# Letting the query/key scratch stores of the attention projection drain into the softmax stage, with the SBUF rearrangement this needs, and a narrower gather source in the combine stage

A Trainium2 kernel in raw Bass, reviewed for correctness before it was run.

## The reference

~~~python
import numpy as np
import jax
import jax.numpy as jnp
def _softmax(x, axis=-1):
    return jax.nn.softmax(x, axis=axis)
def _gelu(x):
    return jax.nn.gelu(x, approximate=True)
def _silu(x):
    return jax.nn.silu(x)
def _sigmoid(x):
    return jax.nn.sigmoid(x)
def _layernorm(x, axis=-1, eps=1e-05):
    m = jnp.mean(x, axis=axis, keepdims=True)
    v = jnp.var(x, axis=axis, keepdims=True)
    return (x - m) / jnp.sqrt(v + eps)
def _scatter_add(tgt, idx, src, axis=0):
    return tgt.at[idx].add(src)
def _segment_sum(src, seg, n):
    return jax.ops.segment_sum(src, seg, n)
kernel_name = 'mk_macaron_d1_jaxref_r8_fdc018'
def setup_inputs(seed: int=0):
    np.random.seed(seed)
    _w = jnp.asarray
    def _L0_attn_setup():
        import jax, jax.numpy as jnp
        import numpy as np
        D_MODEL = 256
        N_HEADS = 16
        HEAD_DIM = D_MODEL // N_HEADS
        key = jax.random.key(seed)
        ks = jax.random.split(key, 5)
        b, l, d = (2, 256, D_MODEL)
        x = jax.random.normal(ks[0], (b, l, d), dtype=jnp.float32)
        s_qkv = 1.0 / np.sqrt(d)
        W_qkv = jax.random.uniform(ks[1], (3 * d, d), dtype=jnp.float32, minval=-s_qkv, maxval=s_qkv)
        b_qkv = jax.random.uniform(ks[2], (3 * d,), dtype=jnp.float32, minval=-s_qkv, maxval=s_qkv)
        W_out = jax.random.uniform(ks[3], (d, d), dtype=jnp.float32, minval=-s_qkv, maxval=s_qkv)
        b_out = jax.random.uniform(ks[4], (d,), dtype=jnp.float32, minval=-s_qkv, maxval=s_qkv)
        return {'x': x, 'W_qkv': W_qkv, 'b_qkv': b_qkv, 'W_out': W_out, 'b_out': b_out}
    _L0_attn_in = _L0_attn_setup()
    def _L0_ffn_setup():
        import jax, jax.numpy as jnp
        import numpy as np
        HIDDEN = 256
        N_EXPERTS = 8
        N_SHARED = 2
        TOP_K = 2
        MOE_FF = 176
        SHARED_FF = N_SHARED * MOE_FF
        SCALE = 2.5
        BATCH, SEQ = (2, 128)
        key = jax.random.key(seed)
        ks = jax.random.split(key, 8)
        s = 0.02
        return {'hidden_states': jax.random.normal(ks[0], (BATCH, SEQ, HIDDEN), jnp.float32), 'gate_w': jax.random.normal(ks[1], (N_EXPERTS, HIDDEN), jnp.float32) * s, 'shared_wg': jax.random.normal(ks[2], (SHARED_FF, HIDDEN), jnp.float32) * s, 'shared_wu': jax.random.normal(ks[3], (SHARED_FF, HIDDEN), jnp.float32) * s, 'shared_wd': jax.random.normal(ks[4], (HIDDEN, SHARED_FF), jnp.float32) * s, 'exp_wg': jax.random.normal(ks[5], (N_EXPERTS, MOE_FF, HIDDEN), jnp.float32) * s, 'exp_wu': jax.random.normal(ks[6], (N_EXPERTS, MOE_FF, HIDDEN), jnp.float32) * s, 'exp_wd': jax.random.normal(ks[7], (N_EXPERTS, HIDDEN, MOE_FF), jnp.float32) * s}
    _L0_ffn_in = _L0_ffn_setup()
    _d = {'L0_attn_x': _L0_attn_in['x'], 'L0_attn_W_qkv': _L0_attn_in['W_qkv'], 'L0_attn_b_qkv': _L0_attn_in['b_qkv'], 'L0_attn_W_out': _L0_attn_in['W_out'], 'L0_attn_b_out': _L0_attn_in['b_out'], 'L0_ffn_gate_w': _L0_ffn_in['gate_w'], 'L0_ffn_shared_wg': _L0_ffn_in['shared_wg'], 'L0_ffn_shared_wu': _L0_ffn_in['shared_wu'], 'L0_ffn_shared_wd': _L0_ffn_in['shared_wd'], 'L0_ffn_exp_wg': _L0_ffn_in['exp_wg'], 'L0_ffn_exp_wu': _L0_ffn_in['exp_wu'], 'L0_ffn_exp_wd': _L0_ffn_in['exp_wd']}
    _x0 = _d['L0_attn_x']
    _d['L0_attn_x'] = jax.random.normal(jax.random.fold_in(jax.random.key(seed), 1), (4, 1024, 256), dtype=_x0.dtype)
    del _x0
    return _d
def reference(L0_attn_x, L0_attn_W_qkv, L0_attn_b_qkv, L0_attn_W_out, L0_attn_b_out, L0_ffn_gate_w, L0_ffn_shared_wg, L0_ffn_shared_wu, L0_ffn_shared_wd, L0_ffn_exp_wg, L0_ffn_exp_wu, L0_ffn_exp_wd):
    def _L0_attn_ref(x, W_qkv, b_qkv, W_out, b_out):
        import jax, jax.numpy as jnp
        import numpy as np
        D_MODEL = 256
        N_HEADS = 16
        HEAD_DIM = D_MODEL // N_HEADS
        b, l, d = x.shape
        h, e = (N_HEADS, HEAD_DIM)
        qkv = x @ W_qkv.T + b_qkv
        q, k, v = jnp.split(qkv, 3, axis=-1)
        q = q.reshape(b, l, h, e)
        k = k.reshape(b, l, h, e)
        v = v.reshape(b, l, h, e)
        scale = 1.0 / jnp.sqrt(jnp.float32(e))
        scores = jnp.einsum('bqhe,bkhe->bhqk', q, k) * scale
        causal = jnp.tril(jnp.ones((l, l), dtype=bool))
        scores = jnp.where(causal[None, None], scores, -jnp.inf)
        attn = jax.nn.softmax(scores, axis=-1)
        out = jnp.einsum('bhqk,bkhe->bqhe', attn, v)
        out = out.reshape(b, l, d)
        out = out @ W_out.T + b_out
        return out
    def _L0_ffn_ref(hidden_states, gate_w, shared_wg, shared_wu, shared_wd, exp_wg, exp_wu, exp_wd):
        import jax, jax.numpy as jnp
        import numpy as np
        HIDDEN = 256
        N_EXPERTS = 8
        N_SHARED = 2
        TOP_K = 2
        MOE_FF = 176
        SHARED_FF = N_SHARED * MOE_FF
        SCALE = 2.5
        BATCH, SEQ = (2, 128)
        B, S, D = hidden_states.shape
        T = B * S
        xf = hidden_states.reshape(T, D)
        scores = jax.nn.sigmoid(xf @ gate_w.T)
        topk_w, topk_idx = jax.lax.top_k(scores, TOP_K)
        topk_w = topk_w / (topk_w.sum(axis=-1, keepdims=True) + 1e-20)
        topk_w = topk_w * SCALE
        shared_out = jax.nn.silu(xf @ shared_wg.T) * (xf @ shared_wu.T) @ shared_wd.T
        h = jax.nn.silu(jnp.einsum('td,efd->etf', xf, exp_wg)) * jnp.einsum('td,efd->etf', xf, exp_wu)
        all_out = jnp.einsum('etf,edf->etd', h, exp_wd)
        picked = all_out[topk_idx, jnp.arange(T)[:, None]]
        routed_out = (topk_w[..., None] * picked).sum(axis=1)
        return (shared_out + routed_out).reshape(B, S, D)
    x = L0_attn_x
    x = x + 0.5 * _L0_ffn_ref(_layernorm(x, axis=-1), L0_ffn_gate_w, L0_ffn_shared_wg, L0_ffn_shared_wu, L0_ffn_shared_wd, L0_ffn_exp_wg, L0_ffn_exp_wu, L0_ffn_exp_wd)
    x = x + _L0_attn_ref(_layernorm(x, axis=-1), L0_attn_W_qkv, L0_attn_b_qkv, L0_attn_W_out, L0_attn_b_out)
    x = x + 0.5 * _L0_ffn_ref(_layernorm(x, axis=-1), L0_ffn_gate_w, L0_ffn_shared_wg, L0_ffn_shared_wu, L0_ffn_shared_wd, L0_ffn_exp_wg, L0_ffn_exp_wu, L0_ffn_exp_wd)
    return x
_drawn_inputs = setup_inputs
def setup_inputs(seed=0):
    import zlib
    import numpy as np
    out = dict(_drawn_inputs(seed))
    spreads = {}
    factors = {'L0_ffn_shared_wg': 2.873,
     'L0_ffn_shared_wu': 2.839,
     'L0_ffn_shared_wd': 2.84,
     'L0_ffn_gate_w': 3.099,
     'L0_ffn_exp_wg': 2.689}
    for name, (base, spread) in spreads.items():
        noise = np.random.default_rng([zlib.crc32(name.encode()), seed]).standard_normal(out[name].shape)
        drawn = base * np.exp(spread * noise) if base else spread * noise
        out[name] = jnp.asarray(drawn.astype(out[name].dtype))
    for name, factor in factors.items():
        out[name] = (out[name] * factor).astype(out[name].dtype)
    return out
~~~

## The kernel before

This version passed the check below.

Parts that the change does not touch are left out, as marked.

~~~python
from contextlib import ExitStack
import concourse.bass as bass
from concourse import mybir
ALU = mybir.AluOpType
ACT = mybir.ActivationFunctionType
AX = mybir.AxisListType
F32 = mybir.dt.float32
F32R = mybir.dt.float32r
BF16 = mybir.dt.bfloat16
F16 = mybir.dt.float16
I32 = mybir.dt.int32
U32 = mybir.dt.uint32
ds = bass.ds
P = 128
TOP_K = 2
PARTS = 3
ROUTED_SCALE = 2.5
HALF = 0.5
EPS = 1e-5
def steps(eng, total, unroll):
    for n in range(unroll):
        yield n, n
# ... lines 23 to 33 left out
def semaphores(nc, stack, tag):
# ... lines 35 to 38 left out
    def sem(name):
        made.append(nc.alloc_semaphore(f"{tag}_{name}"))
# ... lines 41 to 64 left out
def feed_forward(nc, tag, S, X, ST, MV, ident, w_up, w_down, w_shared, gate, xn_dram, y_dram, out_dram):
    D, NT, NS, FF, E, NJ = S.D, S.NT, S.NS, S.FF, S.E, S.NJ
    with ExitStack() as ctx:
        def sb(name, shape, dt=F32):
            return ctx.enter_context(nc.sbuf_tensor(f"{tag}_{name}", shape, dt))
        HF = NS * FF
        WU = [sb("WUh", [P, 2, 2, HF], F32R), sb("WUl", [P, 2, 2, HF], F32R)]
        WS = [sb("WSh", [P, 3, D], F32R), sb("WSl", [P, 3, D], F32R)]
        RSTD = sb("RSTD", [P, NT])
        OFF = sb("OFF", [P, NT])
        W12 = sb("W12", [P, TOP_K, NT])
        slots_u = sb("slots_u", [P, TOP_K, NT], U32)
        with ExitStack() as inner:
            W = inner.enter_context(nc.sbuf_tensor(f"{tag}_W", [P, E, S.BLOCK], F32R))
            tok_u = inner.enter_context(nc.sbuf_tensor(f"{tag}_tok_u", [P, NJ], U32))
            unit_i = inner.enter_context(nc.sbuf_tensor(f"{tag}_unit_i", [P, NJ], I32))
# ... lines 81 to 84 left out
def front_stage(nc, tag, S, X, ST, MV, ident, w_up, w_down, w_shared, gate, xn_dram,
                W, WU, WS, RSTD, OFF, W12, slots_u, tok_u, unit_i):
    D, NT, NS, FF, E, NJ = S.D, S.NT, S.NS, S.FF, S.E, S.NJ
    FA, FB = S.FA, S.FB
    NG = NT * TOP_K
    NW = NT // 4
    HF = NS * FF
    CHUNKS = [(at, min(P, HF - at)) for at in range(0, HF, P)]
    HC = len(CHUNKS)
    CH = NG // 8
    NF = S.FRONT
    assert NW == E == 8 and HC == 3 and NF == 2
    XBLOCK = E - NF
    RING = 3
    with ExitStack() as c1:
        sem = semaphores(nc, c1, f"{tag}1")
        def sb(name, shape, dt=F32):
            return c1.enter_context(nc.sbuf_tensor(f"{tag}1_{name}", shape, dt))
        def ps(name, shape):
            return c1.enter_context(nc.psum_tensor(f"{tag}1_{name}", shape, F32))
        RAWS = sb("RAWS", [P, 4 * HF + HC * D])
        RAW = sb("RAW", [P, 2 * (4 * FF + 2 * D)])
        XT = sb("XT", [P, 2, 2 * 2 * 4 * P], F32R)
        XN = sb("XN", [P, 2, 4, D])
        GW = sb("GW", [P, 2, E])
        GWhl = sb("GWhl", [P, 2, 2 * E], F32R)
        GWh0 = sb("GWh0", [P, 2, 2 * E], F32R)
        LT = sb("LT", [P, 2, 4 * P])
        ADD = sb("ADD", [2 * E, E])
        H = sb("H", [P, 2, 4 * P])
        hs = [sb("hh", [P, NF, HC, 4 * P], F32R), sb("hl", [P, NF, HC, 4 * P], F32R)]
        SEL = sb("SEL", [P, E, NT], BF16)
        M12 = sb("M12", [P, TOP_K, NT])
        PMAX = sb("PMAX", [P, NT])
        DEN = sb("DEN", [P, NT])
# ... lines 120 to 124 left out
        CNT = sb("CNT", [P, E])
        CNTi = sb("CNTi", [P, E], I32)
        NTI = sb("NTI", [P, E])
        CT = sb("CT", [P, E])
        BASE = sb("BASE", [P, E])
        RF = sb("RF", [P, NG, 2], F16)
        TF = sb("TF", [P, NG, 2], F16)
# ... lines 132 to 137 left out
        EN = E * NT
# ... lines 139 to 142 left out
        CUM, EXC, SLOT = [taken(RAWS, n * EN, EN).rearrange("p (e t) -> p e t", e=E) for n in range(4, 7)]
        PRE = taken(RAWS, 7 * EN, EN)
        TOT = taken(XN2, 0, EN)
        OH = taken(XN2, EN, TOP_K * EN).rearrange("p (k t e) -> p k t e", k=TOP_K, e=E)
        GE = taken(XN2, 3 * EN, NJ * E).rearrange("p (j e) -> p j e", e=E)
        TSEL = taken(XN2, 3 * EN + NJ * E, CH * NJ).bitcast(F16).rearrange("p (b g j) -> p b g j", b=2, g=CH)
        LT2 = LT[:, :, :].rearrange("p k n -> p (k n)")
        EQT = taken(LT2, 0, CH * NJ).bitcast(F16).rearrange("p (b g j) -> p b g j", b=2, g=CH)
        SL = taken(LT2, CH * NJ, NG).rearrange("p (k t) -> p k t", k=TOP_K)
        SLi = taken(LT2, CH * NJ + NG, NG).bitcast(I32).rearrange("p (k t) -> p k t", k=TOP_K)
        Ri, Ti = [taken(LT2, CH * NJ + n * NG, NG).bitcast(I32) for n in (2, 3)]
        UF = taken(LT2, CH * NJ + 4 * NG, NJ)
        RSEL = H[:, :, :].rearrange("p b n -> p (b n)").bitcast(F16).rearrange("p (b g r) -> p b g r", b=2, g=CH)
# ... lines 156 to 207 left out
        RA, RB = 4 * FF, 4 * FF + D
        SHARED_IN = 16 * (2 * NS + HC)
        EXPERT_IN = 16 * 3
# ... lines 211 to 282 left out
        def _(act):
# ... lines 284 to 293 left out
            def keep_xn(q):
                act.wait_ge(xn_ready, 4 * q + 4)
                act.dma_start(xn_dram[q * 4 * P:(q + 1) * 4 * P, :].rearrange("(i p) d -> p i d", p=P),
                              XN[:, q % 2, :, :]).then_inc(xn_out[q % 2], 16)
            def copy_logits(q):
                act.wait_ge(lt_done, q + 1)
# ... lines 300 to 366 left out
        def _(dve):
# ... lines 368 to 380 left out
            def aggregate(h):
# ... lines 382 to 384 left out
                nc.vector.tensor_scalar(RSTD[:, h * NT // 2:(h + 1) * NT // 2], MV[:, h * NT // 2:(h + 1) * NT // 2, 1],
                                        EPS, None, ALU.add).then_inc(rstd_in, 1)
            def invert(h):
                dve.wait_ge(rstd_out, h + 1)
# ... lines 389 to 554 left out
        def _(pe):
            def transpose_x(q, j):
# ... lines 557 to 559 left out
                for i in range(2):
                    for c in range(2):
                        last = nc.tensor.transpose(ps_x[j][:, (2 * c + i) * P:(2 * c + i + 1) * P],
                                                   XN[:, q % 2, 2 * j + i, c * P:(c + 1) * P], ident[:, :])
                last.then_inc(xT_done, 1)
            def logits(q):
# ... lines 566 to 580 left out
            def up(w, m):
                n = HC * w + m
                at, used = CHUNKS[m]
                for a in range(2):
                    if a == 0 and n >= 2:
                        pe.wait_ge(h_ready, n - 1)
                    if a == 1 and n >= 1:
                        pe.wait_ge(silu_done, n)
                    place = ps_u[(2 * n + a) % RING]
                    for i, (c, x, b) in enumerate(split_passes(2)):
                        last = nc.tensor.matmul(place[0:used, :], WU[b][:, c, a, at:at + used],
# ... lines 592 to 645 left out
def expert_stage(nc, tag, S, ident, W, tok_u, unit_i, xn_dram, y_dram):
    D, FF, E, NJ = S.D, S.FF, S.E, S.NJ - 1
    FA, FB = S.FA, S.FB
    with ExitStack() as c2:
        def sb(name, shape, dt=F32):
            return c2.enter_context(nc.sbuf_tensor(f"{tag}2_{name}", shape, dt))
        def ps(name):
            return [c2.enter_context(nc.psum_tensor(f"{tag}2_{name}{i}", [P, 512], F32)) for i in range(2)]
        sem = semaphores(nc, c2, f"{tag}2")
        XG = sb("XG", [P, 4, D])
        xs = [sb("xh", [P, 2, D], F32R), sb("xl", [P, 2, D], F32R)]
        SG = sb("SG", [P, 2, FF])
        H = sb("H", [P, 2, FF])
        hh = sb("hh", [P, 2, 2 * P], F32R)
        hl = sb("hl", [FA, 2, P], F32R)
        YS = sb("YS", [P, 4, D])
# ... lines 662 to 678 left out
        def _(pool):
            for j in range(NJ):
                if j >= 4:
                    pool.wait_ge(xT_done, j - 3)
                nc.gpsimd.indirect_dma_start(
                    out=XG[:, j % 4, :], out_offset=None, in_=xn_dram[:, :],
                    in_offset=bass.IndirectOffsetOnAxis(ap=tok_u[:, j:j + 1], axis=0)
                ).then_inc(gathered[j % 4], 16)
        @block.sync
        def _(sp):
            for j, k in [(j, j % 4) for j in range(NJ)]:
                sp.wait_ge(y_copied, j + 1)
                sp.dma_start(y_dram[ds(j * P, P), :], YS[:, k, :]).then_inc(y_out[k], 16)
            for k in range(4):
                sp.wait_ge(y_out[k], 16 * len(range(k, NJ, 4)))
# ... lines 694 to 752 left out
        def _(pe):
            W_at = W[:, :, :].rearrange("p e f -> p (e f)")
            U = 12
# ... lines 756 to 809 left out
def combine_stage(nc, tag, S, X, ST, ident, WU, WS, RSTD, OFF, W12, slots_u, y_dram, out_dram):
    D, NT, NS, FF = S.D, S.NT, S.NS, S.FF
    HF = NS * FF
    CHUNKS = [(at, min(P, HF - at)) for at in range(0, HF, P)]
    HC = len(CHUNKS)
    T0 = 4 * S.FRONT
    NW = (NT - T0) // 4
    RING = 4
    assert HC == 3 and NW * 5 <= NT
    with ExitStack() as c3:
        sem = semaphores(nc, c3, f"{tag}3")
        def sb(name, shape, dt=F32):
            return c3.enter_context(nc.sbuf_tensor(f"{tag}3_{name}", shape, dt))
        def ps(name, n):
            return [c3.enter_context(nc.psum_tensor(f"{tag}3_{name}{i}", [P, 512], F32)) for i in range(n)]
        YG = sb("YG", [P, RING, TOP_K, D])
        XN = sb("XN", [P, 4 * NW, D])
        xs = [sb("xh", [P, 2, 2, 4 * P], F32R), sb("xl", [P, 2, 2, 4 * P], F32R)]
        H = sb("H", [P, 2, 4 * P])
        hs = [sb("hh", [P, 2, HC, 4 * P], F32R), sb("hl", [P, 2, HC, 4 * P], F32R)]
        ps_x, ps_u, ps_y = ps("ps_x", 2), ps("ps_u", 4), ps("ps_y", 2)
        gathered = [sem(f"gathered{i}") for i in range(RING)]
        xn_ready = sem("xn_ready")
        xT_done = sem("xT_done")
# ... lines 834 to 841 left out
        shared_added = sem("shared_added")
        mixed = sem("mixed")
        added = sem("added")
        stored = sem("stored")
        block = c3.enter_context(nc.Block())
        @block.gpsimd
        def _(pool):
            for t in range(NT):
                if t >= RING:
                    pool.wait_ge(added, t - RING + 1)
                for c in range(TOP_K):
                    nc.gpsimd.indirect_dma_start(
                        out=YG[:, t % RING, c, :], out_offset=None, in_=y_dram[:, :],
                        in_offset=bass.IndirectOffsetOnAxis(ap=slots_u[:, c, t:t + 1], axis=0)
                    ).then_inc(gathered[t % RING], 16)
        @block.sync
        def _(sp):
            if out_dram is not None:
                for t in range(NT):
                    sp.wait_ge(added, t + 1)
                    if t >= T0:
                        sp.wait_ge(shared_added, (t - T0) // 2 + 1)
                    sp.dma_start(out_dram[t * P:(t + 1) * P, :], X[:, t, :]).then_inc(stored, 16)
                sp.wait_ge(stored, 16 * NT)
        @block.scalar
        def _(act):
            def normalise(w):
                for i in range(4 * w, 4 * w + 4):
                    t = T0 + i
                    nc.scalar.activation(XN[:, i, :], X[:, t, :], ACT.Identity, scale=RSTD[:, t:t + 1],
                                         bias=OFF[:, t:t + 1]).then_inc(xn_ready, 1)
            def x_high(w, j):
# ... lines 874 to 908 left out
        def _(dve):
# ... lines 910 to 939 left out
            def add_routed():
                t = routed_so_far[0]
                for c in range(TOP_K):
                    if c == 0:
                        dve.wait_ge(gathered[t % RING], 16 * TOP_K * (t // RING + 1))
                        if t >= T0:
                            dve.wait_ge(xn_ready, t - T0 + 1)
                            if t < shared_so_far[0]:
                                dve.wait_ge(shared_added, (t - T0) // 2 + 1)
                    else:
                        dve.wait_ge(mixed, t + 1)
                    nc.vector.scalar_tensor_tensor(X[:, t, :], YG[:, t % RING, c, :], W12[:, c, t:t + 1], X[:, t, :],
                                                   ALU.mult, ALU.add).then_inc(added if c else mixed, 1)
                routed_so_far[0] += 1
            def statistics(most):
                for t in range(counted[0], min(counted[0] + most, routed_so_far[0], max(shared_so_far[0], T0))):
                    if out_dram is None:
                        dve.wait_ge(added, t + 1)
                        if t >= T0:
                            dve.wait_ge(shared_added, (t - T0) // 2 + 1)
                        nc.vector.bn_stats(ST[:, t, :], X[:, t, :])
                    counted[0] += 1
            x_low(0, 0)
# ... lines 963 to 993 left out
        def _(pe):
            def transpose_window(w):
                for j in range(2):
# ... lines 997 to 999 left out
                    for i in range(2):
                        for c in range(2):
                            last = nc.tensor.transpose(ps_x[j][:, (2 * c + i) * P:(2 * c + i + 1) * P],
                                                       XN[:, 4 * w + 2 * j + i, c * P:(c + 1) * P], ident[:, :])
                    last.then_inc(xT_done, 1)
            def up(w, m):
# ... lines 1006 to 1038 left out
            down(NW - 1)
def attention(nc, S, X, ST, MV, ident, w_qkv, b_qk, b_v, w_out, b_out):
    with ExitStack() as ctx:
        V = ctx.enter_context(nc.sbuf_tensor("V", [P, S.NT, S.HEADS, S.HD + 1], F32))
        qk_dram = nc.dram_tensor("qk_scratch", (S.B, S.G, PARTS, P, S.L), BF16, kind="Internal").ap()
        x_dram = nc.dram_tensor("x_scratch", (S.T, S.D), F32, kind="Internal").ap()
        QO = [ctx.enter_context(nc.sbuf_tensor(f"QO{i}", [P, S.HEADS // S.G, S.L], BF16)) for i in range(4)]
        KO = [ctx.enter_context(nc.sbuf_tensor(f"KO{i}", [P, S.HEADS // S.G, S.L], BF16)) for i in range(4)]
        WO = [ctx.enter_context(nc.sbuf_tensor(f"WO{n}", [P, 2, S.D], F32R)) for n in ("h", "l")]
        BO = ctx.enter_context(nc.sbuf_tensor("BO", [P, S.D], F32))
        identb = ctx.enter_context(nc.sbuf_tensor("identb", [P, P], BF16))
        neg = ctx.enter_context(nc.sbuf_tensor("neg", [P, 2, P], BF16))
        project_stage(nc, S, X, ST, MV, ident, w_qkv, b_qk, b_v, w_out, b_out, V, QO, KO, WO, BO, identb, neg,
                      qk_dram, x_dram)
        X0 = ctx.enter_context(nc.sbuf_tensor("X0", [P, FIRST_ROWS, S.D], F32))
        softmax_stage(nc, S, ident, identb, neg, V, X, QO, KO, BO, X0, qk_dram, x_dram)
        output_stage(nc, S, X, ST, ident, WO, BO, X0, x_dram)
PAIRS = ((0, 0), (0, 1), (1, 0), (1, 1), (0, 2), (2, 0))
EARLY = 2
FIRST_ROWS = 8
NEG = -1e30
def load_operand(eng, S, QO, KO, qk_dram, g, n, done):
    HD, GF = S.HD, S.D // S.G
    part, (q, kk) = n // 2, PAIRS[n // 2]
    operand, src, at = (QO, q, 0) if n % 2 == 0 else (KO, kk, GF)
    eng.dma_start(operand[g % 4][part * HD:(part + 1) * HD, :, :].rearrange("e (h c) l -> e h c l", h=2),
                  qk_dram[g // S.G, g % S.G, src, at:at + GF, :]
                  .rearrange("(h e c) l -> e h c l", h=2, c=2)).then_inc(done, 16)
def project_stage(nc, S, X, ST, MV, ident, w_qkv, b_qk, b_v, w_out, b_out, V, QO, KO, WO, BO, identb, neg,
                  qk_dram, x_dram):
    D, NT, HD, HEADS, G, L = S.D, S.NT, S.HD, S.HEADS, S.G, S.L
    GF = D // G
    W = 4 * P
    assert G == 4
    NW = S.T // W
    with ExitStack() as c:
        def sb(name, shape, dt=F32):
            return c.enter_context(nc.sbuf_tensor(f"p_{name}", shape, dt))
        def ps(name, n=2):
            return [c.enter_context(nc.psum_tensor(f"p_{name}{i}", [P, 512], F32)) for i in range(n)]
        sem = semaphores(nc, c, "p")
        WR = sb("WR", [P, 2, 3 * D])
        Wh = sb("Wh", [P, 2, 3 * D], F32R)
        Wl = sb("Wl", [P, 2, 3 * D], F32R)
        BQK = sb("BQK", [P, G])
        WOR = sb("WOR", [P, 2, D])
        BV = sb("BV", [P, D])
        RSTD = sb("RSTD", [P, NT])
        XN = sb("XN", [P, 4, D])
        xs = [sb("xh", [P, 2, 2, W], F32R), sb("xl", [P, 2, 2, W], F32R)]
        QK = sb("QK", [P, 2, G, PARTS, W], BF16)
        ONE = sb("ONE", [len(PAIRS) * HD, P], BF16)
        REST = sb("REST", [P, 2, W])
        zero_b = sb("zero_b", [P, 2, P], BF16)
        ps_x, ps_qk, ps_v = ps("ps_x"), ps("ps_qk"), ps("ps_v")
        X2 = X[:, :, :].rearrange("p t d -> p (t d)")
        MV2 = MV[:, :, :].rearrange("p t s -> p (t s)")
        V2 = V[:, :, :, :].rearrange("p t h e -> p (t h e)")
        weights_in = sem("weights_in")
        weights_hi = sem("weights_hi")
        weights = sem("weights")
        ones = sem("ones")
        consts = sem("consts")
        chain = sem("chain")
        rstd_in = sem("rstd_in")
# ... lines 1104 to 1107 left out
        xl_done = sem("xl_done")
        qk_done = sem("qk_done")
        part1_done = sem("part1_done")
        rest_done = sem("rest_done")
        part2_done = sem("part2_done")
        part3_done = sem("part3_done")
        x_out = sem("x_out")
        early_in = sem("early_in")
        out_in = sem("out_in")
        out_hi = sem("out_hi")
        out_lo = sem("out_lo")
        filled = sem("filled")
        qk_out = [[sem(f"qk_out{k}{g}") for g in range(G)] for k in range(2)]
        v_done = sem("v_done")
        v_copied = sem("v_copied")
        block = c.enter_context(nc.Block())
        @block.sync
        def _(sp):
            sp.dma_start(WR[:, :, :], w_qkv.rearrange("(c p) f -> p c f", p=P)).then_inc(weights_in, 16)
            sp.dma_start(BQK[:, :], b_qk).then_inc(weights_in, 16)
            sp.dma_start(BV[:, :], b_v.rearrange("(a f) -> a f", a=1)
                         .to_broadcast([P, D])).then_inc(weights_in, 16)
            sp.dma_start(x_dram.rearrange("(t p) d -> p t d", p=P), X[:, :, :]).then_inc(x_out, 16)
            sp.dma_start(WOR[:, :, :], w_out.rearrange("(c p) f -> p c f", p=P)).then_inc(out_in, 16)
            sp.dma_start(BO[:, :], b_out.rearrange("(a f) -> a f", a=1).to_broadcast([P, D])).then_inc(out_in, 16)
            sp.wait_ge(ones, 2)
            for k in range(4):
                sp.dma_start(KO[k][len(PAIRS) * HD:len(PAIRS) * HD + PARTS, :, :], ONE[:, :]).then_inc(filled, 16)
            loads = [(g, n) for g in range(EARLY) for n in range(2 * len(PAIRS))]
            for n in range(NW * G):
                w, g = n // G, n % G
                for at, m in loads[n - 8:n - 7] if n >= 8 else ():
                    if m == 0:
                        for k in range(2):
                            sp.wait_ge(qk_out[k][at], 16)
                    load_operand(sp, S, QO, KO, qk_dram, at, m, early_in)
                cols = slice(w % 2 * W, (w % 2 + 1) * W)
                sp.wait_ge(part3_done, n + 1)
                sp.dma_start(qk_dram[w // 2, g, :, :, cols].rearrange("t p l -> p t l"),
                             QK[:, w % 2, g, :, :]).then_inc(qk_out[w % 2][g], 16)
            for k in range(2):
                for g in range(G):
                    sp.wait_ge(qk_out[k][g], 16 * (NW // 2))
            sp.wait_ge(x_out, 16)
            sp.wait_ge(early_in, 16 * len(loads))
            sp.wait_ge(filled, 16 * 4)
            sp.wait_ge(out_in, 32)
            sp.wait_ge(consts, 3)
        @block.gpsimd
        def _(pool):
            nc.gpsimd.memset(V[:, :, :, HD:HD + 1], 1.0).then_inc(ones, 1)
            nc.gpsimd.memset(ONE[:, :], 1.0).then_inc(ones, 1)
            pool.wait_ge(weights_hi, 1)
            nc.gpsimd.tensor_tensor(Wl[:, 1, :], WR[:, 1, :], Wh[:, 1, :].bitcast(F32),
                                    ALU.subtract).then_inc(weights, 1)
            nc.gpsimd.memset(zero_b[:, :, :], 0.0).then_inc(consts, 1)
            pool.wait_ge(consts, 1)
            nc.gpsimd.affine_select(out=neg[:, :, :], in_=zero_b[:, :, :], compare_op=ALU.is_ge, fill=NEG, base=0,
                                    pattern=[[0, 2], [-1, P]], channel_multiplier=1).then_inc(consts, 1)
            nc.gpsimd.tensor_copy(identb[:, :], ident[:, :]).then_inc(consts, 1)
            for n in range(NW * G):
                pool.wait_ge(part2_done, n + 1)
                if n == 6:
                    pool.wait_ge(out_hi, 1)
                    nc.gpsimd.tensor_tensor(WO[1][:, :, :], WOR[:, :, :], WO[0][:, :, :].bitcast(F32),
                                            ALU.subtract).then_inc(out_lo, 1)
                parts = QK[:, n // G % 2, n % G, :, :]
                nc.gpsimd.tensor_tensor(parts[:, 2, :], REST[:, n % 2, :], parts[:, 1, :],
                                        ALU.subtract).then_inc(part3_done, 1)
        @block.scalar
        def _(act):
# ... lines 1179 to 1192 left out
            def part_2(n, k, g):
                act.wait_ge(rest_done, n + 1)
                nc.scalar.activation(QK[:, k, g, 1, :], REST[:, g % 2, :], ACT.Copy).then_inc(part2_done, 1)
            for i in range(4):
                x_high(0, 0, i)
            for w, k in steps(act, NW, 2):
                if isinstance(w, int) and w == 1:
                    act.wait_ge(out_in, 32)
                    nc.scalar.activation(WO[0][:, :, :], WOR[:, :, :], ACT.Copy).then_inc(out_hi, 1)
                for g in range(G):
                    if until(w, 1, NW):
                        x_high(w + 1, 1 - k, g)
                    act.wait_ge(qk_done, G * w + g + 1)
                    if since(w, 2):
                        act.wait_ge(qk_out[k][g], 16 * half(w, k))
                    nc.scalar.activation(QK[:, k, g, 0, :], ps_qk[g % 2][:, :], ACT.Identity,
                                         bias=BQK[:, g:g + 1]).then_inc(part1_done, 1)
                    if g >= 1 or since(w, 1):
# ... lines 1211 to 1213 left out
        def _(dve):
# ... lines 1215 to 1223 left out
            for h in range(2):
                for t in range(h * NT // 2, (h + 1) * NT // 2):
                    last = nc.vector.bn_aggr(MV[:, t, :], ST[:, t, :])
                link(last)
                nc.vector.tensor_scalar(RSTD[:, h * NT // 2:(h + 1) * NT // 2], MV[:, h * NT // 2:(h + 1) * NT // 2, 1],
                                        EPS, None, ALU.add).then_inc(rstd_in, 1)
            invert(0)
            def normalise(w, i):
                if since(w, 1):
                    dve.wait_ge(xT_done, 4 * w + i - 3)
                t = 4 * w + i
                nc.vector.tensor_scalar(XN[:, i, :], X2[:, ds(t * D, D)], MV2[:, ds(2 * t, 1)],
                                        RSTD[:, ds(t, 1)], ALU.subtract, ALU.mult).then_inc(xn_ready, 1)
            def x_low(w, k, i):
# ... lines 1238 to 1253 left out
            for w, k in steps(dve, NW, 2):
                for g in range(G):
# ... lines 1256 to 1262 left out
                    if g >= 2 or since(w, 1):
                        dve.wait_ge(part3_done, G * w + g - 1)
                    nc.vector.scalar_tensor_tensor(REST[:, g % 2, :], ps_qk[g % 2][:, :], BQK[:, g:g + 1],
                                                   QK[:, k, g, 0, :], ALU.add, ALU.subtract).then_inc(rest_done, 1)
                    t = 4 * w + g
                    dve.wait_ge(v_done, t + 1)
# ... lines 1269 to 1274 left out
        def _(pe):
            Ws = (Wh, Wl)
            def transpose_x(w, i):
# ... lines 1278 to 1280 left out
                for c in range(2):
                    last = nc.tensor.transpose(ps_x[i % 2][:, c * P:(c + 1) * P],
                                               XN[:, i, c * P:(c + 1) * P], ident[:, :])
                last.then_inc(xT_done, 1)
            for i in range(4):
# ... lines 1286 to 1292 left out
                    if g >= 2 or since(w, 1):
                        pe.wait_ge(rest_done, G * w + g - 1)
                    for i, (c, a, b) in enumerate(split_passes(2)):
                        wt = Ws[a][:, c, 2 * g * GF:2 * (g + 1) * GF]
                        last = nc.tensor.matmul(ps_qk[g % 2][:, :], wt, xs[b][:, k, c, :], start=i == 0, stop=i == 5)
                    last.then_inc(qk_done, 1)
                    if g >= 2 or since(w, 1):
                        pe.wait_ge(v_copied, 4 * w + g - 1)
                    for i, (c, a, b) in enumerate(split_passes(2)):
                        last = nc.tensor.matmul(ps_v[g % 2][:, 0:D], xs[a][:, k, c, g * P:(g + 1) * P],
                                                Ws[b][:, c, 2 * D:3 * D], start=i == 0, stop=i == 5)
                    last.then_inc(v_done, 1)
def softmax_stage(nc, S, ident, identb, neg, V, ATT, QO, KO, BO, X0, qk_dram, x_dram):
    D, NT, HD, HEADS, G, L = S.D, S.NT, S.HD, S.HEADS, S.G, S.L
    NG = S.B * G
    NQ = L // P
    W = 512
    GH = HEADS // G
    GF = D // G
    V1 = HD + 1
    R = len(PAIRS) * HD
    RM = R + PARTS
    STRIPS = [slice(j * P // 4, (j + 1) * P // 4) for j in range(4)]
    SCALE = float(HD) ** -0.5
    B_STEPS = [(hf, i) for hf in range(2) for i in range(4 * hf + 4)]
    NB = len(B_STEPS)
    DIAGONAL = [n for n, (hf, i) in enumerate(B_STEPS) if i >= 4 * hf]
    Q = P // 4
    NBLK = W // Q
    A_UNITS = [(0, 0, 2, 0), (1, 1, 1, 0), (0, 1, 1, 15), (1, 1, 1, 1), (0, 0, 2, 1), (0, 0, 1, 15), (1, 1, 1, 2), (0, 0, 2, 2),
# ... lines 1323 to 1326 left out
    NA = len(A_UNITS)
# ... lines 1328 to 1330 left out
    A_AFTER = ((0, 1, 2, 0), (1, 1, 1, 0), (1, 1, 0, 0), (2, 0, 1, 1),
               (1, 0, 0, 3), (0, 1, 1, 2), (0, 2, 1, 1), (1, 2, 2, 0),
               (0, 0, 0, 2), (0, 0, 1, 1), (2, 0, 1, 0), (1, 0, 0, 3))
    V_AFTER = ((0, 0, 0, 1), (1, 0, 0, 1), (0, 0, 0, 1), (0, 0, 0, 0),
               (0, 1, 0, 1), (0, 0, 1, 0), (0, 0, 0, 0), (1, 0, 0, 1),
               (0, 0, 0, 0), (0, 1, 0, 0), (0, 1, 0, 0), (1, 0, 0, 0))
    V_LATE = 2
    OUT_0, OUT_1, MAX_AT = (8, 1), (3, 2), (8, 1)
    COPY_0, COPY_1 = (4, 3), (1, 0)
    MAX_N = MAX_AT[0]
    UNITS = [(n, h) for n in range(NB) for h in range(GH)]
    AHEAD = 12
    a_order = [(1, v) for v in range(AHEAD, NA)] + [(2, v) for v in range(AHEAD)]
    v_order = [(1, n) for n in range(NB - V_LATE, NB)] + [(0, n) for n in range(NB - V_LATE)]
    A_AT, V_AT, USES = {}, {}, []
# ... lines 1346 to 1350 left out
    NU = len(USES)
    FIRST = NA + 1 + AHEAD
    SLOTS_A = 4
# ... lines 1354 to 1371 left out
    RING = 3
    SLOTS = 6
    LOAD = 2 * len(PAIRS) * 16
    PLACE = PARTS * 16
    assert GH == 4 and D // G == 64 and GH * NB % RING == 0 and NB * 2 % SLOTS == 0 and NB == 2 * len(PAIRS)
    assert not a_order and not v_order and NU == NA + 3 and sum(map(sum, A_AFTER)) == NA
    with ExitStack() as c:
        def sb(name, shape, dt=F32):
            return c.enter_context(nc.sbuf_tensor(f"s_{name}", shape, dt))
        def ps(name, shape):
            return c.enter_context(nc.psum_tensor(f"s_{name}", shape, F32))
        sem = semaphores(nc, c, "s")
        def ring(name, n):
            return [sem(f"{name}{i}") for i in range(n)]
        VG = [sb(f"VG{i}", [P, NQ, GH * V1]) for i in range(4)]
        PR = sb("PR", [P, SLOTS, 2, W])
        MX = sb("MX", [P, 2, 2, NBLK])
        NM = sb("NM", [P, 2 * NBLK])
        NMT = sb("NMT", [P, Q])
        NMR = sb("NMR", [P, Q])
        NMS = sb("NMS", [P, PARTS, Q], BF16)
        OS = sb("OS", [P, W])
        RC = sb("RC", [P, 2, 4, GH])
        ps_a = [ps(f"ps_a{i}", [P, W]) for i in range(SLOTS_A)]
        ps_b = [ps(f"ps_b{i}", [P, W]) for i in range(RING)]
        ps_o = ps("ps_o", [P, W])
        ATT2 = ATT[:, :, :].rearrange("p t d -> p (t d)")
        V2 = V[:, :, :, :].rearrange("p t h e -> p t (h e)")
        presets = sem("presets")
# ... lines 1401 to 1421 left out
        def turn(g, k, back):
            return g - back, (k - back) % 4
        @block.sync
        def _(sp):
            def place_max(g):
                k = g % 4
                for r, ready in enumerate((max1_done, max2_done, max3_done)):
                    sp.wait_ge(ready, g + 1)
                    sp.dma_start(QO[k][R + r:R + r + 1, :, :], NMS[:, r, :]).then_inc(max_rows[k], 16)
            for g in range(EARLY, 3):
                for n in range(NB):
                    load_operand(sp, S, QO, KO, qk_dram, g, n, operands[g])
            place_max(0)
            for g in range(NG):
                for n in range(NB):
                    if g + 3 < NG:
                        if NB * g + n > 0:
                            sp.wait_ge(pv_done, NB * g + n)
                        load_operand(sp, S, QO, KO, qk_dram, g + 3, n, operands[(g + 3) % 4])
                    if g == NG - 3 and n == 0:
                        sp.dma_start(X0[:, :, :], x_dram[0:FIRST_ROWS * P, :].rearrange("(t p) d -> p t d", p=P)
                                     ).then_inc(rows_in, 16)
                    if n == MAX_N and g + 1 < NG:
                        place_max(g + 1)
        @block.gpsimd
        def _(pool):
# ... lines 1448 to 1466 left out
            for g in range(NG):
                k = g % 4
                for n in range(NB):
# ... lines 1470 to 1479 left out
                    if n == 3 and g == NG - 2:
                        pool.wait_ge(rows_in, 16)
                        nc.gpsimd.tensor_tensor(X0[:, :, :], X0[:, :, :],
                                                BO[:, :].unsqueeze(1).to_broadcast([P, FIRST_ROWS, D]),
                                                ALU.add).then_inc(biased, 1)
                    if n == MAX_N and g + 1 < NG:
                        split_max(g + 1)
        @block.scalar
        def _(act):
# ... lines 1489 to 1493 left out
            for g, k in [(n, n % 4) for n in range(NG)]:
                for n, h in UNITS:
# ... lines 1496 to 1499 left out
                    if h == 0 and (n >= SLOTS // 2 or since(g, 1)):
                        act.wait_ge(pv_done, NB * g + n + 1 - SLOTS // 2)
                    nc.scalar.activation(PR[:, u // 2 % SLOTS, u % 2, 0:W - lo], ps_b[u % RING][:, lo:W], ACT.Exp,
                                         scale=SCALE).then_inc(exp_done, 1)
                    if (n, h) == COPY_0:
# ... lines 1505 to 1565 left out
        def _(pe):
            def a_unit(g, k, v):
                src, s0, halves, m = A_UNITS[v]
                keys = W if src else Q * (m + 1)
                q, slot = a_slot(g, k, v)
                if v == 0 and since(g, EARLY):
                    pe.wait_ge(operands[k], LOAD * (quarter(g, k) + (k >= EARLY)))
                if not isinstance(g, int) or q >= SLOTS_A:
                    pe.wait_ge(slot_read, q + 1 - SLOTS_A)
                if src == 0:
                    scores = ps_a[slot][:, 0:halves * keys].rearrange("p (s n) -> p s n", s=halves)
                    for strip in STRIPS:
                        nc.tensor.matmul(scores[strip, :, keys - Q:keys], identb[:, strip], neg[:, 0:halves, strip],
                                         start=True, stop=False, skip_group_check=True)
                for s in range(s0, s0 + halves):
# ... lines 1581 to 1583 left out
                    for h, strip in enumerate(STRIPS):
                        last = nc.tensor.matmul(ps_a[slot][strip, at:at + keys], QO[k][0:R, h, row:row + Q],
                                                KO[k][0:R, h, first:first + keys], start=src == 1,
                                                stop=True, skip_group_check=True)
                last.then_inc(a_done, 1)
# ... lines 1589 to 1595 left out
            def b_unit(g, k, n, h):
# ... lines 1597 to 1599 left out
                if u == 0:
                    pe.wait_ge(max_rows[k], PLACE * (quarter(g, k) + 1))
                if u >= RING or since(g, 1):
                    pe.wait_ge(exp_done, GH * NB * g + u + 1 - RING)
                for strip in STRIPS:
                    last = nc.tensor.matmul(ps_b[u % RING][strip, lo:W],
                                            KO[k][0:RM, h, i * P + strip.start:i * P + strip.stop],
                                            QO[k][0:RM, h, hf * W + lo:(hf + 1) * W], start=True, stop=True)
                last.then_inc(b_done, 1)
            def v_step(g, k, n):
# ... lines 1610 to 1654 left out
def output_stage(nc, S, X, ST, ident, WO, BO, X0, x_dram):
    D, NT = S.D, S.NT
    NP = NT // 2
    with ExitStack() as c:
        def sb(name, shape, dt=F32):
            return c.enter_context(nc.sbuf_tensor(f"o_{name}", shape, dt))
        def ps(name):
            return [c.enter_context(nc.psum_tensor(f"o_{name}{i}", [P, 512], F32)) for i in range(4)]
        sem = semaphores(nc, c, "o")
        AT = sb("AT", [P, 4, 2 * D])
        xs = [sb("ah", [P, 4, 2, 2 * P], F32R), sb("al", [P, 4, 2, 2 * P], F32R)]
        ST2 = ST[:, :, :].rearrange("p t s -> p (t s)")
        ps_x, ps_y = ps("ps_x"), ps("ps_y")
        X2 = X[:, :, :].rearrange("p t d -> p (t d)")
        XI = sb("XI", [P, NT - FIRST_ROWS, D])
        x_tiles = x_dram.rearrange("(t p) d -> p t d", p=P)
        NW = (NT - FIRST_ROWS) // 4
        x_in = [sem(f"x_in{i}") for i in range(NW)]
# ... lines 1673 to 1687 left out
        def _(pool):
            for w in range(NW):
                pool.wait_ge(x_in[w], 16)
                tiles = XI[:, 4 * w:4 * w + 4, :]
                nc.gpsimd.tensor_tensor(tiles, tiles, BO[:, :].unsqueeze(1).to_broadcast([P, 4, D]),
                                        ALU.add).then_inc(biased, 1)
        @block.scalar
# ... lines 1695 to 1762 left out
def macaron(nc, x, w_up, w_down, w_shared, gate, w_qkv, b_qk, b_v, w_out, b_out, out):
    S = Shapes(x, w_up, w_down, gate)
    x_rows = x.rearrange("b l d -> (b l) d")
    out_rows = out.rearrange("b l d -> (b l) d")
    with ExitStack() as ctx:
        xn_dram = nc.dram_tensor("xn_scratch", (S.T, S.D), F32, kind="Internal").ap()
        y_dram = nc.dram_tensor("y_scratch", (S.NJ * P, S.D), F32, kind="Internal").ap()
        X = ctx.enter_context(nc.sbuf_tensor("X", [P, S.NT, S.D], F32))
        ST = ctx.enter_context(nc.sbuf_tensor("ST", [P, S.NT, 6], F32))
        MV = ctx.enter_context(nc.sbuf_tensor("MV", [P, S.NT, 2], F32))
        ident = ctx.enter_context(nc.sbuf_tensor("ident", [P, P], F32))
        x_tiles = x_rows.rearrange("(t p) d -> p t d", p=P)
        x_in = [nc.alloc_semaphore(f"x_in{n}") for n in range(4)]
        stats = nc.alloc_semaphore("stats")
        def tiles(n):
            return slice(n * S.NT // 4, (n + 1) * S.NT // 4)
        ident_done = nc.alloc_semaphore("ident_done")
# ... lines 1780 to 1802 left out
def kernel(**inputs):
# ... lines 1804 to 1827 left out
    for name, v in laid.items():
        arrays[f"in_{name}"] = np.ascontiguousarray(v)
        args.append(nc.dram_tensor(f"in_{name}", v.shape, mybir.dt.from_np(v.dtype), kind="ExternalInput").ap())
    shape = a["attn_x"].shape
    args.append(nc.dram_tensor("out", shape, F32, kind="ExternalOutput").ap())
# ... lines 1833 to 1836 left out
~~~

## The change

The projection stage used to hold its end until every store of the split query/key parts into `qk_dram` had landed. The change moves the `QK` staging buffer and its `qk_out` semaphores into a scope around both the projection and softmax stages. Projection then waits only for the stores that group 2's loads need, and softmax waits for the rest just before it places the first row maxima. To pay for the longer life of `QK`, `XN` and `REST` become views of `X0`, which is now allocated earlier. The combine stage also limits its gather source to the `NJ - 1` blocks that the expert stage writes.

~~~diff
--- before.py
+++ after.py
@@ -850,9 +850,9 @@
                 if t >= RING:
                     pool.wait_ge(added, t - RING + 1)
                 for c in range(TOP_K):
                     nc.gpsimd.indirect_dma_start(
-                        out=YG[:, t % RING, c, :], out_offset=None, in_=y_dram[:, :],
+                        out=YG[:, t % RING, c, :], out_offset=None, in_=y_dram[0:(S.NJ - 1) * P, :],
                         in_offset=bass.IndirectOffsetOnAxis(ap=slots_u[:, c, t:t + 1], axis=0)
                     ).then_inc(gathered[t % RING], 16)
         @block.sync
         def _(sp):
@@ -1047,12 +1047,16 @@
         WO = [ctx.enter_context(nc.sbuf_tensor(f"WO{n}", [P, 2, S.D], F32R)) for n in ("h", "l")]
         BO = ctx.enter_context(nc.sbuf_tensor("BO", [P, S.D], F32))
         identb = ctx.enter_context(nc.sbuf_tensor("identb", [P, P], BF16))
         neg = ctx.enter_context(nc.sbuf_tensor("neg", [P, 2, P], BF16))
-        project_stage(nc, S, X, ST, MV, ident, w_qkv, b_qk, b_v, w_out, b_out, V, QO, KO, WO, BO, identb, neg,
-                      qk_dram, x_dram)
         X0 = ctx.enter_context(nc.sbuf_tensor("X0", [P, FIRST_ROWS, S.D], F32))
-        softmax_stage(nc, S, ident, identb, neg, V, X, QO, KO, BO, X0, qk_dram, x_dram)
+        with ExitStack() as stores:
+            QK = stores.enter_context(nc.sbuf_tensor("QK", [P, 2, S.G, PARTS, 4 * P], BF16))
+            sem = semaphores(nc, stores, "qk")
+            qk_out = [[sem(f"out{k}{g}") for g in range(S.G)] for k in range(2)]
+            project_stage(nc, S, X, ST, MV, ident, w_qkv, b_qk, b_v, w_out, b_out, V, QO, KO, WO, BO, identb, neg,
+                          X0, QK, qk_out, qk_dram, x_dram)
+            softmax_stage(nc, S, ident, identb, neg, V, X, QO, KO, BO, X0, QK, qk_out, qk_dram, x_dram)
         output_stage(nc, S, X, ST, ident, WO, BO, X0, x_dram)
 PAIRS = ((0, 0), (0, 1), (1, 0), (1, 1), (0, 2), (2, 0))
 EARLY = 2
 FIRST_ROWS = 8
@@ -1064,9 +1068,9 @@
     eng.dma_start(operand[g % 4][part * HD:(part + 1) * HD, :, :].rearrange("e (h c) l -> e h c l", h=2),
                   qk_dram[g // S.G, g % S.G, src, at:at + GF, :]
                   .rearrange("(h e c) l -> e h c l", h=2, c=2)).then_inc(done, 16)
 def project_stage(nc, S, X, ST, MV, ident, w_qkv, b_qk, b_v, w_out, b_out, V, QO, KO, WO, BO, identb, neg,
-                  qk_dram, x_dram):
+                  X0, QK, qk_out, qk_dram, x_dram):
     D, NT, HD, HEADS, G, L = S.D, S.NT, S.HD, S.HEADS, S.G, S.L
     GF = D // G
     W = 4 * P
     assert G == 4
@@ -1083,13 +1087,12 @@
         BQK = sb("BQK", [P, G])
         WOR = sb("WOR", [P, 2, D])
         BV = sb("BV", [P, D])
         RSTD = sb("RSTD", [P, NT])
-        XN = sb("XN", [P, 4, D])
+        XN = X0[:, 0:4, :]
         xs = [sb("xh", [P, 2, 2, W], F32R), sb("xl", [P, 2, 2, W], F32R)]
-        QK = sb("QK", [P, 2, G, PARTS, W], BF16)
         ONE = sb("ONE", [len(PAIRS) * HD, P], BF16)
-        REST = sb("REST", [P, 2, W])
+        REST = X0[:, 4:8, :].rearrange("p (b t) d -> p b (t d)", b=2)
         zero_b = sb("zero_b", [P, 2, P], BF16)
         ps_x, ps_qk, ps_v = ps("ps_x"), ps("ps_qk"), ps("ps_v")
         X2 = X[:, :, :].rearrange("p t d -> p (t d)")
         MV2 = MV[:, :, :].rearrange("p t s -> p (t s)")
@@ -1116,9 +1119,8 @@
         out_in = sem("out_in")
         out_hi = sem("out_hi")
         out_lo = sem("out_lo")
         filled = sem("filled")
-        qk_out = [[sem(f"qk_out{k}{g}") for g in range(G)] for k in range(2)]
         v_done = sem("v_done")
         v_copied = sem("v_copied")
         block = c.enter_context(nc.Block())
         @block.sync
@@ -1145,10 +1147,10 @@
                 sp.wait_ge(part3_done, n + 1)
                 sp.dma_start(qk_dram[w // 2, g, :, :, cols].rearrange("t p l -> p t l"),
                              QK[:, w % 2, g, :, :]).then_inc(qk_out[w % 2][g], 16)
             for k in range(2):
-                for g in range(G):
-                    sp.wait_ge(qk_out[k][g], 16 * (NW // 2))
+                for g in range(EARLY, 3):
+                    sp.wait_ge(qk_out[k][g], 16)
             sp.wait_ge(x_out, 16)
             sp.wait_ge(early_in, 16 * len(loads))
             sp.wait_ge(filled, 16 * 4)
             sp.wait_ge(out_in, 32)
@@ -1301,9 +1303,9 @@
                     for i, (c, a, b) in enumerate(split_passes(2)):
                         last = nc.tensor.matmul(ps_v[g % 2][:, 0:D], xs[a][:, k, c, g * P:(g + 1) * P],
                                                 Ws[b][:, c, 2 * D:3 * D], start=i == 0, stop=i == 5)
                     last.then_inc(v_done, 1)
-def softmax_stage(nc, S, ident, identb, neg, V, ATT, QO, KO, BO, X0, qk_dram, x_dram):
+def softmax_stage(nc, S, ident, identb, neg, V, ATT, QO, KO, BO, X0, QK, qk_out, qk_dram, x_dram):
     D, NT, HD, HEADS, G, L = S.D, S.NT, S.HD, S.HEADS, S.G, S.L
     NG = S.B * G
     NQ = L // P
     W = 512
@@ -1430,8 +1432,11 @@
                     sp.dma_start(QO[k][R + r:R + r + 1, :, :], NMS[:, r, :]).then_inc(max_rows[k], 16)
             for g in range(EARLY, 3):
                 for n in range(NB):
                     load_operand(sp, S, QO, KO, qk_dram, g, n, operands[g])
+            for k in range(2):
+                for g in range(G):
+                    sp.wait_ge(qk_out[k][g], 16 * (S.T // (8 * P)))
             place_max(0)
             for g in range(NG):
                 for n in range(NB):
                     if g + 3 < NG:
~~~

## The check

The check is the build for the chip, then a run in the instruction-level simulator with its race detector on. The run must end, and the outputs must be finite and agree with the reference within bounds. The ways it can end:

A. it passes
B. a data race: two accesses to the same memory (SBUF, PSUM or DRAM) that nothing orders, a PSUM bank conflict among them
C. a semaphore race: a wait that different increments can meet, or an increment or clear that is not ordered with a wait and can change what the wait sees
D. deadlock or hang: instructions wait on each other for ever, whether the build finds the cycle, the simulator stops, or the run times out
E. NaN or inf turns up in an output or on the way
F. wrong values: finite, but they differ from the reference by more than the check allows
G. a read of memory that was never written or still holds another tile's data, or an access out of bounds
H. the build refuses the kernel: no space, an operand or instruction that the hardware rules do not allow, or a check of the builder such as low-precision accumulation
I. the chip stops the program with an error

## The review, before the run

Sizes used: T = 4096, NT = 32, D = 256, G = 4, W = 512, so NW = 8.

**Stores left in flight (`QK` to `qk_dram`).** The DMA reads `QK[:, w % 2, g, :, :]`. `QK` is entered on `stores`, which closes only after `softmax_stage`, so no `s_` tensor can take its bytes. Softmax receives `QK` but none of the code shown writes it. SP waits for every `qk_out` before `place_max(0)`, inside the softmax block, so the release of `QK` before `output_stage` is ordered.

**Counts.** Each `qk_out[k][g]` receives 16 for each w of parity k, which is four stores and 64 in total. The new wait is `16 * (S.T // (8 * P))` = 16 * 4 = 64, the full count. It cannot pass early and it cannot hang, because all stores were issued in projection.

**The partial wait.** Group 2 reads `qk_dram[0, 2]`, whose columns come from w = 0 and w = 1. `for g in range(EARLY, 3)` is g = 2, and `sp.wait_ge(qk_out[k][g], 16)` covers both k. Could part of a later store fill the 16? `act.wait_ge(qk_out[k][g], 16 * half(w, k))` stands before the write of the same `QK` slot. The w = 2 store therefore cannot be issued until w = 0 has given its whole 16. The earlier version already used this form for groups 0 and 1; for group 1 the wait at n = 20 comes after later stores on the same semaphore.

**DRAM reads.** Stores that may still be running belong to w = 6 and 7, which is `qk_dram[3, ...]`. The group 2 loads touch `qk_dram[0, 2]`. Loads of group 3 and later follow the full wait on the same SP stream. All visible loads in softmax are issued by SP.

**`X0` as `XN` and `REST`.** `X0[:, 0:4, :]` is [P, 4, 256]. `X0[:, 4:8, :].rearrange("p (b t) d -> p b (t d)", b=2)` is [P, 2, 512], contiguous in its last dimension. The views are disjoint and have the old shapes and dtype, so the waits inside projection still apply. Softmax writes `X0` by DMA only at `g == NG - 3`. That is past the stage boundary, which already had to order SBUF reuse between stages.

**SBUF space.** In projection, `XN` (4096 B) plus `REST` (4096 B) are replaced by `X0` (8192 B). The total stays near 212112 B per partition, which built before. In softmax the persistent tensors with `X0` and `QK` come to 173312 B. `VG` 8704, `PR` 24576, `OS` 2048 and about 960 of small buffers bring it to 209600 B. That is below the projection total and below 208 KiB (212992 B), the usable size the Trainium skill's SBUF page gives. PSUM is unchanged.

**Semaphore lifetime.** The eight `qk` semaphores come from the same helper on `stores`, so the projection's cleanup, which handles its own `made` list, should not touch them. Their cleanup comes after the softmax block has closed. The helper's body is partly hidden, so this place deserves the least trust: a cleanup that swept a range of numbers rather than its own list would disturb live counts. The eight extra live semaphores in softmax look affordable.

**Deadlock.** The new SP wait depends only on DMAs already issued, so engines waiting for `place_max(0)` are delayed but not blocked.

**Gather bound.** `expert_stage` writes `S.NJ - 1` blocks, and `y_dram[0:(S.NJ - 1) * P, :]` is exactly those rows at offset 0 with the same row pitch. With 8192 assignments over 8 experts, the rounded-up block count is at most floor((8192 + 8 * 127) / 128) = 71. The scratch layout admits NJ = 72, and that fits. The earlier version could not use an unwritten row without producing NaN.

**Names and numerics.** `QK` and `qk_out00` clash with nothing shown. The arithmetic is unchanged.

Chances: A 0.91, B 0.025, C 0.02, D 0.01, E 0.005, F 0.005, G 0.005, H 0.015, I 0.005.
Forecast: A

## The result

The version passed the check. It also gave the right result on a Trainium2 chip.

## An earlier try

An earlier version of this change was refused by the build:

~~~text
AssertionError: ran out of SBUF while allocating tensor o_XI (dt.float32[128, 24, 256]); need 24576B, have 14944B (base=214400, top=229344)
  line 1805, in macaron: attention(nc, S, X, ST, MV, ident, w_qkv, b_qk, b_v, w_out, b_out)
  line 1058, in attention: output_stage(nc, S, X, ST, ident, WO, BO, X0, x_dram)
  line 1673, in output_stage: XI = sb("XI", [P, NT - FIRST_ROWS, D])
  line 1664, in sb: return c.enter_context(nc.sbuf_tensor(f"o_{name}", shape, dt))
~~~

From that version to this one:

~~~diff
--- before.py
+++ after.py
@@ -1042,61 +1042,62 @@
         V = ctx.enter_context(nc.sbuf_tensor("V", [P, S.NT, S.HEADS, S.HD + 1], F32))
         qk_dram = nc.dram_tensor("qk_scratch", (S.B, S.G, PARTS, P, S.L), BF16, kind="Internal").ap()
         x_dram = nc.dram_tensor("x_scratch", (S.T, S.D), F32, kind="Internal").ap()
         QO = [ctx.enter_context(nc.sbuf_tensor(f"QO{i}", [P, S.HEADS // S.G, S.L], BF16)) for i in range(4)]
         KO = [ctx.enter_context(nc.sbuf_tensor(f"KO{i}", [P, S.HEADS // S.G, S.L], BF16)) for i in range(4)]
         WO = [ctx.enter_context(nc.sbuf_tensor(f"WO{n}", [P, 2, S.D], F32R)) for n in ("h", "l")]
         BO = ctx.enter_context(nc.sbuf_tensor("BO", [P, S.D], F32))
         identb = ctx.enter_context(nc.sbuf_tensor("identb", [P, P], BF16))
         neg = ctx.enter_context(nc.sbuf_tensor("neg", [P, 2, P], BF16))
-        QK = ctx.enter_context(nc.sbuf_tensor("QK", [P, 2, S.G, PARTS, 4 * P], BF16))
-        sem = semaphores(nc, ctx, "qk")
-        qk_out = [[sem(f"out{k}{g}") for g in range(S.G)] for k in range(2)]
-        project_stage(nc, S, X, ST, MV, ident, w_qkv, b_qk, b_v, w_out, b_out, V, QO, KO, WO, BO, identb, neg,
-                      QK, qk_out, qk_dram, x_dram)
         X0 = ctx.enter_context(nc.sbuf_tensor("X0", [P, FIRST_ROWS, S.D], F32))
-        softmax_stage(nc, S, ident, identb, neg, V, X, QO, KO, BO, X0, QK, qk_out, qk_dram, x_dram)
+        with ExitStack() as stores:
+            QK = stores.enter_context(nc.sbuf_tensor("QK", [P, 2, S.G, PARTS, 4 * P], BF16))
+            sem = semaphores(nc, stores, "qk")
+            qk_out = [[sem(f"out{k}{g}") for g in range(S.G)] for k in range(2)]
+            project_stage(nc, S, X, ST, MV, ident, w_qkv, b_qk, b_v, w_out, b_out, V, QO, KO, WO, BO, identb, neg,
+                          X0, QK, qk_out, qk_dram, x_dram)
+            softmax_stage(nc, S, ident, identb, neg, V, X, QO, KO, BO, X0, QK, qk_out, qk_dram, x_dram)
         output_stage(nc, S, X, ST, ident, WO, BO, X0, x_dram)
 PAIRS = ((0, 0), (0, 1), (1, 0), (1, 1), (0, 2), (2, 0))
 EARLY = 2
 FIRST_ROWS = 8
 NEG = -1e30
 def load_operand(eng, S, QO, KO, qk_dram, g, n, done):
     HD, GF = S.HD, S.D // S.G
     part, (q, kk) = n // 2, PAIRS[n // 2]
     operand, src, at = (QO, q, 0) if n % 2 == 0 else (KO, kk, GF)
     eng.dma_start(operand[g % 4][part * HD:(part + 1) * HD, :, :].rearrange("e (h c) l -> e h c l", h=2),
                   qk_dram[g // S.G, g % S.G, src, at:at + GF, :]
                   .rearrange("(h e c) l -> e h c l", h=2, c=2)).then_inc(done, 16)
 def project_stage(nc, S, X, ST, MV, ident, w_qkv, b_qk, b_v, w_out, b_out, V, QO, KO, WO, BO, identb, neg,
-                  QK, qk_out, qk_dram, x_dram):
+                  X0, QK, qk_out, qk_dram, x_dram):
     D, NT, HD, HEADS, G, L = S.D, S.NT, S.HD, S.HEADS, S.G, S.L
     GF = D // G
     W = 4 * P
     assert G == 4
     NW = S.T // W
     with ExitStack() as c:
         def sb(name, shape, dt=F32):
             return c.enter_context(nc.sbuf_tensor(f"p_{name}", shape, dt))
         def ps(name, n=2):
             return [c.enter_context(nc.psum_tensor(f"p_{name}{i}", [P, 512], F32)) for i in range(n)]
         sem = semaphores(nc, c, "p")
         WR = sb("WR", [P, 2, 3 * D])
         Wh = sb("Wh", [P, 2, 3 * D], F32R)
         Wl = sb("Wl", [P, 2, 3 * D], F32R)
         BQK = sb("BQK", [P, G])
         WOR = sb("WOR", [P, 2, D])
         BV = sb("BV", [P, D])
         RSTD = sb("RSTD", [P, NT])
-        XN = sb("XN", [P, 4, D])
+        XN = X0[:, 0:4, :]
         xs = [sb("xh", [P, 2, 2, W], F32R), sb("xl", [P, 2, 2, W], F32R)]
         ONE = sb("ONE", [len(PAIRS) * HD, P], BF16)
-        REST = sb("REST", [P, 2, W])
+        REST = X0[:, 4:8, :].rearrange("p (b t) d -> p b (t d)", b=2)
         zero_b = sb("zero_b", [P, 2, P], BF16)
         ps_x, ps_qk, ps_v = ps("ps_x"), ps("ps_qk"), ps("ps_v")
         X2 = X[:, :, :].rearrange("p t d -> p (t d)")
         MV2 = MV[:, :, :].rearrange("p t s -> p (t s)")
         V2 = V[:, :, :, :].rearrange("p t h e -> p (t h e)")
         weights_in = sem("weights_in")
         weights_hi = sem("weights_hi")
         weights = sem("weights")
         ones = sem("ones")
~~~

## Which parts matter

Each of these was run through the same check:

- the change without its part at lines 1120 to 1120 (from `qk_out = [[sem(f"qk_out{k}{g}") for g in range(G)] for k in range(2)]`) of the kernel before: failed with a semaphore race ("SemaphoreRace: Pool (I-10555) clears semaphore 144:p_qk_out13 from 64 to 0 but is not ordered after these increments of it, which may then land after it: /   SP (I-9249) (incremented it to 64)")
- the change without its part at lines 1149 to 1150 (from `for g in range(G):`) of the kernel before: passed the check

## Why

**Semaphore lifetime.** The store counters outlive the projection because they come from `sem = semaphores(nc, stores, "qk")`, and `stores` closes after `softmax_stage`. The run that kept the old local `qk_out = [[sem(f"qk_out{k}{g}") for g in range(G)] for k in range(2)]` decides this. That line shadows the parameter, so the stores count on `p_` semaphores. The detector reported that Pool "clears semaphore 144:p_qk_out13 from 64 to 0", not ordered after the SP increments. The value was already 64 in that run; the fault was the missing order. With that slip, softmax would also wait on `qk` semaphores that no visible line increments. By reading that is a hang, but the race was reported first and the hang was not run.

**The moved wait.** Each `qk_out[k][g]` gets 16 from each of four windows, so it reaches 64. Softmax waits for `16 * (S.T // (8 * P))` = 16 * 4 = 64 on all eight, before `place_max(0)` and before SP's loads of groups 3 and later. This orders three things: those loads, the release of `QK`, and the clear of the `qk` semaphores. Restoring the old full wait in the projection also passed. The shorter wait is therefore a relaxation and not a repair. The version without the softmax wait was not run; by reading, SP's stores of windows 6 and 7 already follow ACT's waits for the stores of windows 0 to 5.

**The short wait in the projection.** Group 2's loads read only `qk_dram[0, 2]`, written by windows 0 and 1. `for g in range(EARLY, 3)` gives g = 2, and a count of 16 on each k must mean those two stores. The Trainium skill's DMA page warns that several transfers sharing a semaphore can fill a count between them. Here ACT's `act.wait_ge(qk_out[k][g], 16 * half(w, k))` comes before `QK` is rewritten. SP's next store to that slot follows `part3_done`, which depends on that rewrite. The next increment therefore cannot start before the first 16 is whole. Without the ACT wait, 16 could be a mixture; not run.

**Space.** The earlier try held `QK` in `ctx`, and the build refused `o_XI`: "need 24576B, have 14944B". `QK` is 2 * 4 * 3 * 512 * 2 = 24576 B. With it closed before `output_stage`, 39520 B are free at that point, and `XI` leaves 14944 B.

`QK` must close while `X0` lives on, so `X0` is now entered first, which puts it in the projection as well. `XN` and `REST` together are 8192 B, exactly the size of `X0`. Making them views keeps the projection at 212112 B of tensors. Subtracting the tensors from the printed base leaves 16512 B taken below them, hence about 212832 B in all. Keeping `XN` and `REST` separate would need 220304 B and would not fit; that variant was not run.

**The views.** `X0[:, 0:4, :]` and the regrouped `X0[:, 4:8, :]` are disjoint and keep their old shapes. Softmax loads `X0` only at `g == NG - 3`. No `pv_done` wait stands at that point, since `g + 3 < NG` is false there; SP's last one before it is at g = NG - 4, n = NB - 1, for 12 * 12 + 11 = 155, long after the projection's readers.

**Gather source.** `y_dram[0:(S.NJ - 1) * P, :]` matches the `NJ - 1` blocks that the expert stage stores. It was never run alone, so the evidence does not say what it contributes. The bodies of `semaphores`, `half` and `since` are among the omitted lines. The passing run supports the reading of them given here but does not show them.

## On a chip

The version gave the right result on a Trainium2 chip, so what stays open is other DMA timings: how late the last `QK` stores land relative to softmax's loads. By the Trainium skill's DMA page, sharing a queue does not order a read after an earlier write, but a full completion count does. The code waits for the whole 16 of windows 0 and 1 before group 2's loads and for the full 64 before the later ones, so the ordering rests on the page and on the code, not on the timing of one run.

## The review in hindsight

The forecast was right. The deciding step was the count: "which is four stores and 64 in total", set against the moved wait and joined to the observation that ACT's wait keeps window 2's store behind window 0's 16. It also placed the least trust in semaphore lifetime, which is the part whose omission produced the semaphore race.

There is one real gap. The review summed the projection and softmax budgets but not `output_stage`. It said only that "the release of `QK` before `output_stage` is ordered". Space in that stage is what refused the earlier try. The sum was available from the code: 148736 B of lasting tensors without `QK`, plus 8192, 16384 and 24576 B for `AT`, `xs` and `XI`, is 197888 B, which fits. Adding `QK` gives 222464 B, over the 212992 B the review itself used as its limit.

## What to carry to other kernels

When a wait for outstanding stores is moved past a stage's end, move everything those stores touch with it: the source buffer, the semaphores and their clear. A leftover local definition that shadows the longer-lived semaphores was enough to fail here, even though the count had already reached its final value.
Sum the memory of every later stage that a longer-lived buffer reaches, and close its scope before the first stage that does not need it, after a wait for everything that still reads or writes it.
Where one semaphore serves several stores, check that a wait for a partial count cannot be met by a mixture; find the line that holds the next store back until the earlier one has landed in full.
